# A change to a kernel

A Trainium2 kernel in raw Bass. Each change is traced through the code before it is run; then its result is given, and at the end why.

## The inputs

The reference program's inputs, by name, type and shape:

~~~text
x: float32 [8, 256, 512]
ctx_2048: float32 [8, 256, 512]
L0_xattn_gamma: float32 []
L0_ffn_gate_up_packed: int32 [2816, 64]
L0_ffn_gate_up_scales: float16 [4, 2816]
L0_ffn_down_packed: int32 [512, 176]
L0_ffn_down_scales: float16 [11, 512]
L1_xattn_Wq: float32 [512, 512]
L1_xattn_bq: float32 [512]
L1_xattn_Wkv: float32 [512, 1024]
L1_xattn_bkv: float32 [1024]
L1_xattn_Wp: float32 [512, 512]
L1_xattn_bp: float32 [512]
L1_ffn_w1: float32 [2048, 512]
L1_ffn_b1: float32 [2048]
L1_ffn_w2: float32 [512, 2048]
L1_ffn_b2: float32 [512]
~~~

## The kernel

This version passes the check below. Parts that the changes do not touch are left out, as marked.

~~~python
from contextlib import ExitStack
import concourse.bass as bass
from concourse import mybir
F32 = mybir.dt.float32
F16 = mybir.dt.float16
BF16 = mybir.dt.bfloat16
I16 = mybir.dt.int16
I32 = mybir.dt.int32
ALU = mybir.AluOpType
ACT = mybir.ActivationFunctionType
AX = mybir.AxisListType
P = 128
B, SEQ, DM = 8, 256, 512
TOK = B * SEQ
NT = TOK // P
CH = DM // P
D0 = 32
HT = P // D0
H1, D1 = 16, 32
FI = 1408
FG = FI // P
FF = 2048
FC = FF // P
TC = 512
NTC = TOK // TC
TPC = TC // P
WS = 8
WP = FF * DM // P // WS
LN_EPS = 1e-5
RMS_EPS = 1e-6
Q_EPS = 1e-8
ROUND = 1.5 * 2.0 ** 23
# ... lines 33 to 38 stand in the diff
class Counter:
    def __init__(self, eng, sem, base=0):
        self.eng, self.sem, self.base, self.n = eng, sem, base, 0
    def count(self, ins):
        ins.then_inc(self.sem, 1)
        self.n += 1
        return self.base + self.n
    def link(self, ins):
        self.eng.wait_ge(self.sem, self.count(ins))
def wait(eng, sem, n):
    if not isinstance(n, int) or n > 0:
        eng.wait_ge(sem, n)
def wait_before(eng, sem, n, passed):
    wait(eng, sem, n)
    if not isinstance(n, int):
        eng.sem_inc(passed, 1)
def in_pairs(eng, turn, first, last):
    with eng.Fori(first // 2, last // 2) as i:
        turn(2 * i, 0)
        turn(2 * i + 1, 1)
def newton(v, own, ve, y, t):
    own.link(v.tensor_tensor(t, y, y, ALU.mult))
    own.link(v.tensor_tensor(t, t, ve, ALU.mult))
    own.link(v.tensor_scalar(t, t, -0.5, 1.5, ALU.mult, ALU.add))
    own.link(v.tensor_tensor(y, y, t, ALU.mult))
def inverse_root(v, own, ve, y, t):
    own.link(v.tensor_scalar(y.bitcast(I32), ve.bitcast(I32), 1, None, ALU.logical_shift_right))
    own.link(v.tensor_scalar(y.bitcast(I32), y.bitcast(I32), -1.0, ROOT_GUESS, ALU.mult, ALU.add))
    for _ in range(3):
        newton(v, own, ve, y, t)
def normaliser(v, own, env):
    mv, ve, tmp, rstd, stats = (env[n] for n in ("mv", "norm_ve", "norm_tmp", "rstd", "stats"))
    for t in range(NT):
        last = own.count(v.bn_aggr(mv[:, t, :], stats[:, t, :]))
    v.wait_ge(own.sem, last)
    own.link(v.tensor_scalar(ve[:, :], mv[:, :, 1], LN_EPS, None, ALU.add))
    inverse_root(v, own, ve[:, :], rstd[:, :], tmp[:, :])
def build(nc, x_in, ctx_in, ctxT_in, gamma_in, gu_in, gus_in, dn_in, dns_in, wq_in, bq_in, wkv_in,
          bkv_in, wp_in, bp_in, w1_in, b1_in, w2_in, b2_in, out):
    with ExitStack() as ctx:
        def sb(name, shape, dt):
            return ctx.enter_context(nc.sbuf_tensor(name, shape, dt))
        env = dict(nc=nc)
        env["x_sb"] = sb("x_sb", [P, NT, DM], F32)
        env["id_f"] = sb("id_f", [P, P], F32)
        env["id_b"] = sb("id_b", [P, P], BF16)
# ... lines 85 to 94 left out
        env["w_gu"] = ffn.enter_context(nc.sbuf_tensor("w_gu", [P, CH, 2 * FI], F16))
        env["gu_loaded"] = [ffn.enter_context(nc.semaphore(f"gu_loaded{g}")) for g in range(CH)]
        mix_rows(env, x_in, ctx_in, ctxT_in, gu_in)
        gated_ffn(env, gus_in, dn_in, dns_in)
        ffn.close()
        env["KT"] = sb("KT", [P, H1, TOK], BF16)
        words = flat(env["KT"][:, :, :]).bitcast(F32)
        env["w_raw"] = [words[:, 0:CH * FF], words[:, CH * FF:2 * CH * FF]]
        env["w_sums"] = sb("w_sums", [P, 2 * WS], F32)
        with ExitStack() as att:
            def asb(name, shape, dt):
                return att.enter_context(nc.sbuf_tensor(name, shape, dt))
            env["V"] = asb("V", [P, H1, NT, D1], BF16)
            env["v_scale"] = asb("v_scale", [P, CH], F32)
            keys_values(env, ctxT_in, wkv_in, bkv_in)
# ... lines 110 to 116 stand in the diff
def constants(env, gamma_in):
    nc, gamma = env["nc"], env["gamma"]
    with ExitStack() as ctx:
        g_loaded = ctx.enter_context(nc.semaphore("g_loaded"))
        blank = ctx.enter_context(nc.semaphore("blank"))
        numbered = ctx.enter_context(nc.semaphore("numbered"))
        part, shift = env["part"], env["shift"]
        block = ctx.enter_context(nc.Block())
        @block.vector
        def _(v):
            v.wait_ge(numbered, 1)
            v.tensor_scalar(shift[:, :], part[:, :], 7, 2, ALU.bitwise_and,
                            ALU.logical_shift_left).then_inc(numbered, 1)
            v.wait_ge(numbered, 2)
            v.tensor_scalar(shift[:, :], shift[:, :], 28, None, ALU.bitwise_xor)
        @block.sync
        def _(sp):
            sp.dma_start(gamma[:, :], gamma_in.partition_broadcast(P)).then_inc(g_loaded, 16)
            sp.wait_ge(g_loaded, 16)
        @block.gpsimd
        def _(pool):
            pool.iota(part[:, :], pattern=[[0, 1]], base=0, channel_multiplier=1).then_inc(numbered, 1)
            pool.memset(env["ones_f"][:, :], 1.0)
            pool.memset(env["id_f"][:, :], 0.0).then_inc(blank, 1)
            pool.memset(env["id_b"][:, :], 0.0).then_inc(blank, 1)
            pool.wait_ge(blank, 2)
            for m in (env["id_f"], env["id_b"]):
                pool.affine_select(out=m[:, :], in_=m[:, :], compare_op=ALU.not_equal, fill=1.0, base=0,
                                   pattern=[[-1, P]], channel_multiplier=1)
def mix_rows(env, x_in, ctx_in, ctxT_in, gu_in):
    nc, x_sb, gamma, id_b = env["nc"], env["x_sb"], env["gamma"], env["id_b"]
# ... lines 148 to 150 left out
    with ExitStack() as ctx:
        def sb(name, shape, dt):
            return ctx.enter_context(nc.sbuf_tensor(name, shape, dt))
        def pb(name, shape, dt):
            return ctx.enter_context(nc.psum_tensor(name, shape, dt))
        def sem(name):
            return ctx.enter_context(nc.semaphore(name))
        xs = [sb(f"xs{i}", [P, HT, DM], F32) for i in range(2)]
        cs = [sb(f"cs{i}", [P, HT, DM], F32) for i in range(2)]
        qs = [sb(f"qs{i}", [P, HT, DM], F16) for i in range(2)]
        ks = [sb(f"ks{i}", [P, HT, DM], F16) for i in range(2)]
        vs = [sb(f"vs{i}", [P, LC, HT, P], F32) for i in range(2)]
        q_hi = sb("q_hi", [P, HT, DM], F16)
        k_hi = sb("k_hi", [P, HT, DM], F16)
# ... lines 165 to 178 left out
        prob = sb("prob", [P, 4, DM], F32)
        weighed = [sb(f"weighed{i}", [P, DM], F32) for i in range(2)]
        e_sums = [sb(f"e_sums{i}", [P, DM], F32) for i in range(2)]
        rinv = sb("rinv", [P, DM], F32)
        psS = [pb(f"psS{i}", [P, DM], F32) for i in range(2)]
        psT = [pb(f"psT{i}", [P, DM], F32) for i in range(2)]
        psO = [pb(f"psO{i}", [P, DM], F32) for i in range(2)]
        psM = pb("psM", [3, NU, P], BF16)
        blank, masks, x_loaded, x_rest = (sem(f"m_{n}") for n in ("blank", "masks", "x_loaded", "x_rest"))
        x_in_s, c_in_s, v_in_s = ([sem(f"m_{n}_in{i}") for i in range(2)] for n in "xcv")
        sp_passed, pool_passed, dve_passed = sem("m_sp_passed"), sem("m_pool_passed"), sem("m_dve_passed")
# ... lines 190 to 194 left out
        scored, maxed = sem("m_scored"), sem("m_maxed")
        parts_ready, turned, mrow_ready = sem("m_parts"), sem("m_turned"), sem("m_mrow")
        tscored, exped, pv_done = sem("m_tscored"), sem("m_exped"), sem("m_pv_done")
        o_read, inverted, mixed_s, added = sem("m_o_read"), sem("m_inverted"), sem("m_mixed"), sem("m_added")
        block = ctx.enter_context(nc.Block())
        def rows4(src, j):
            return src[bass.ds(j * P, P), :].rearrange("(h d) c -> d h c", d=D0)
        @block.sync
        def _(sp):
            def fetch(j, b):
                wait(sp, q_ready, j - 1)
                wait_before(sp, k_ready, j - 1, sp_passed)
                xr, cr = rows4(x_in, j), rows4(ctx_in, j)
                for r in range(4):
                    sp.dma_start(xs[b][r * D0:(r + 1) * D0, :, :], xr).then_inc(x_in_s[b], 16)
                for r in range(4):
                    sp.dma_start(cs[b][r * D0:(r + 1) * D0, :, :], cr).then_inc(c_in_s[b], 16)
            def fetch_v(j, b):
                wait_before(sp, pv_done, NU * (j - 1), sp_passed)
# ... lines 214 to 216 left out
            def turn(j, b):
                fetch(j, b)
                fetch_v(j - 1, 1 - b)
# ... lines 220 to 234 left out
        def _(pool):
            pool.memset(q_lo[:, :], 0.0).then_inc(blank, 1)
            pool.memset(k_lo[:, :], 0.0).then_inc(blank, 1)
# ... lines 238 to 241 left out
            pool.wait_ge(blank, 2)
# ... lines 243 to 248 left out
            def keys(j, b):
# ... lines 250 to 253 left out
            def finish(j, b):
                pool.wait_ge(inverted, HT * (j + 1))
                pool.tensor_tensor(weighed[b][:, :], weighed[b][:, :], rinv[:, :], ALU.mult).then_inc(mixed_s, 1)
                wait_before(pool, mixed_s, j + 1, pool_passed)
                xt = flat(x_sb[:, :, :])[:, bass.ds(j * DM, DM)]
                pool.tensor_tensor(xt, xt, weighed[b][:, :], ALU.add).then_inc(added, 1)
            def turn(j, b):
                keys(j + 1, 1 - b)
                finish(j - 1, 1 - b)
# ... lines 263 to 272 left out
        def _(act):
# ... lines 274 to 278 left out
            def exp(j, n):
                g = NU * j + n
                act.wait_ge(tscored, g + 1)
                wait(act, pv_done, g - 3)
                act.activation(prob[:, n % 4, :], psT[n % 2][:, :], ACT.Exp,
                               scale=float(D0) ** -0.5).then_inc(exped, 1)
# ... lines 285 to 430 left out
            def score(j, b, n):
                h, c = n // LC, n % LC
                g = NU * j + n
                if n == 0:
                    pe.wait_ge(q_ready, j + 1)
                    pe.wait_ge(k_ready, j + 1)
                wait(pe, maxed, g - 1)
                pe.matmul(psS[n % 2][:, :], qs[b][:, h, c * P:(c + 1) * P], ks[b][:, h, :],
                          start=True, stop=True).then_inc(scored, 1)
# ... lines 440 to 450 left out
            def weigh(j, b, n):
                h, c = n // LC, n % LC
                if n == 0:
                    pe.wait_ge(v_in_s[b], 32 * (j - b) + 64)
                pe.wait_ge(exped, NU * j + n + 1)
                if c == 0:
                    wait(pe, o_read, 2 * (HT * j + h - 1))
                pe.matmul(psO[h % 2][:, :], vs[b][:, c, h, :], prob[:, n % 4, :],
                          start=(c == 0), stop=(c == LC - 1)).then_inc(pv_done, 1)
# ... lines 460 to 465 left out
            def turn(j, b):
                for n in range(NU):
                    tscore(j, b, n)
                    if FIRST <= n < FIRST + NU // 2:
                        score(j + 1, 1 - b, 2 * (n - FIRST))
                        score(j + 1, 1 - b, 2 * (n - FIRST) + 1)
                    if n:
                        weigh(j, b, n - 1)
                turn_maxima(j + 1)
                weigh(j, b, NU - 1)
# ... lines 476 to 492 left out
def gated_ffn(env, gus_in, dn_in, dns_in):
    nc, x_sb, id_f, mv, rstd = (env[n] for n in ("nc", "x_sb", "id_f", "mv", "rstd"))
    with ExitStack() as ctx:
        def sb(name, shape, dt):
            return ctx.enter_context(nc.sbuf_tensor(name, shape, dt))
        def pb(name, shape, dt):
            return ctx.enter_context(nc.psum_tensor(name, shape, dt))
        def sem(name):
            return ctx.enter_context(nc.semaphore(name))
# ... lines 502 to 512 left out
        junk = sb("g_junk", [P, DM], BF16)
# ... lines 514 to 522 left out
        block = ctx.enter_context(nc.Block())
# ... lines 524 to 530 left out
        def _(sp):
            sp.dma_start(gu_half[:, :, :], gus_in).then_inc(scales_loaded, 16)
            sp.dma_start(raw_dn[:, :, :], dn_in.rearrange("(g p) n -> p g n", p=P)).then_inc(dn_loaded, 16)
            sp.dma_start(flat(dn_scale[:, :, :]), dns_in.partition_broadcast(P)).then_inc(dn_loaded, 16)
        @block.gpsimd
        def _(pool):
            def turn(t, last=False):
                for p in range(FG):
                    m = FG * t + p
                    for i in SIDES:
                        a, b = part_sum[0][i][p % 3], part_sum[1][i][p % 3]
                        pool.wait_ge(folded, 4 * m + 2 * i + 2)
                        pool.tensor_tensor(a[:, :], a[:, :], b[:, :], ALU.add).then_inc(totalled, 1)
            over_chunks(pool, turn)
# ... lines 545 to 674 left out
            def transpose(t, k):
                pe.wait_ge(xn_ready, TPC * t + k + 1)
                wait(pe, xT_ready, TPC * t + k - 1)
                for c in range(CH):
                    last = pe.transpose(psX[k % 2][:, c, :], xn[k][:, c * P:(c + 1) * P], id_f[:, :])
                last.then_inc(turned, 1)
# ... lines 681 to 709 left out
def keys_values(env, ctxT_in, wkv_in, bkv_in):
    nc, KT, V, v_scale, id_f, id_b = (env[n] for n in ("nc", "KT", "V", "v_scale", "id_f", "id_b"))
    with ExitStack() as ctx:
        def sb(name, shape, dt):
            return ctx.enter_context(nc.sbuf_tensor(name, shape, dt))
        def pb(name, shape, dt):
            return ctx.enter_context(nc.psum_tensor(name, shape, dt))
        def sem(name):
            return ctx.enter_context(nc.semaphore(name))
        w = sb("k_w", [P, CH, 2 * DM], F32)
        bias = sb("k_bias", [P, 2 * DM], F32)
# ... lines 721 to 726 left out
        scale, inv = sb("k_scale", [P, H1], F32), sb("k_inv", [P, H1], F32)
# ... lines 728 to 735 left out
        psT = [pb(f"k_psT{i}", [P, H1, P], BF16) for i in range(2)]
        psA = pb("k_psA", [P, CH, P], F32)
        w_in, b_in, blank, row_ready, pool_scaled = (sem(f"k_{n}") for n in ("w_in", "b_in", "blank", "row_ready",
                                                                            "pool_scaled"))
        wv_in, v_sized, norm_own = sem("k_wv_in"), sem("k_v_sized"), sem("k_norm_own")
        c_in = [sem(f"k_c_in{i}") for i in range(2)]
        sp_passed, act_passed, dve_passed = (sem(f"k_{n}_passed") for n in ("sp", "act", "dve"))
# ... lines 743 to 746 left out
        block = ctx.enter_context(nc.Block())
# ... lines 748 to 750 left out
            def fetch(t, b):
                wait_before(sp, v_done, t - 1, sp_passed)
                src = ctxT_in[:, bass.ds(t * P, P)].rearrange("(c p) n -> p c n", p=P)
                sp.dma_start(cT[b][:, :, :], src).then_inc(c_in[b], 16)
# ... lines 755 to 761 left out
        def _(pool):
            for b in range(2):
                pool.memset(parts[b][:, :, 3, :], 0.0).then_inc(blank, 1)
            pool.wait_ge(row_ready, 1)
            for t in range(1, NT, 2):
                pool.tensor_tensor(vf[:, t, :], vf[:, t, :], inv_row[:, :], ALU.mult).then_inc(pool_scaled, 1)
# ... lines 768 to 841 left out
        def _(pe):
            def multiply(t, b, first=False):
                pe.wait_ge(c_in[b], 8 * (t - b) + 16)
                wait(pe, k_read, t)
                for c in range(CH):
                    mm = pe.matmul(psK[:, :], cT[b][:, c, :], w[:, c, 0:DM], start=(c == 0), stop=(c == CH - 1))
                mm.then_inc(k_done, 1)
# ... lines 849 to 851 left out
                for c in range(CH):
                    mm = pe.matmul(psV[:, :], cT[b][:, c, :], w[:, c, DM:], start=(c == 0), stop=(c == CH - 1))
                mm.then_inc(v_done, 1)
            def transpose(t, b):
                pe.wait_ge(parts_ready, t + 1)
                wait(pe, kt_ready, t - 1)
                for h in range(H1):
                    tr = pe.transpose(psT[b][:, h, :], parts[b][:, h, :, :].rearrange("p a b -> p (a b)"),
                                      id_b[:, :])
                tr.then_inc(turned, 1)
            def turn(t, b):
                multiply(t, b)
                transpose(t - 1, 1 - b)
            pe.wait_ge(w_in, 16)
            pe.wait_ge(blank, 2)
# ... lines 867 to 871 left out
            for c in range(CH):
                tr = pe.transpose(psA[:, c, :], vabs[:, c * P:(c + 1) * P], id_f[:, :])
            tr.then_inc(abs_turned, 1)
            pe.wait_ge(diag_ready, CH)
            for c in range(CH):
                mm = pe.matmul(psA[:, c, :], env["ones_f"][:, :], diag[:, c, :], start=True, stop=True)
            mm.then_inc(spread, 1)
def queries(env, wq_in, bq_in):
    nc, x_sb, mv, rstd, QO, q_scale, id_f, id_b = (env[n] for n in (
        "nc", "x_sb", "mv", "rstd", "QO", "q_scale", "id_f", "id_b"))
    with ExitStack() as ctx:
        def sb(name, shape, dt):
            return ctx.enter_context(nc.sbuf_tensor(name, shape, dt))
        def pb(name, shape, dt):
            return ctx.enter_context(nc.psum_tensor(name, shape, dt))
        def sem(name):
            return ctx.enter_context(nc.semaphore(name))
        w = sb("q_w", [P, CH, DM], F32)
        bias = sb("q_bias", [P, DM], F32)
# ... lines 891 to 894 left out
        scale, inv = sb("q_sc", [P, H1], F32), sb("q_inv", [P, H1], F32)
        psX = [pb(f"q_psX{i}", [P, CH, P], F32) for i in range(2)]
        psQ = [pb(f"q_psQ{i}", [P, DM], F32) for i in range(2)]
        psT = [pb(f"q_psT{i}", [P, H1, P], BF16) for i in range(2)]
        w_in, blank = sem("q_w_in"), sem("q_blank")
        act_passed, dve_passed = sem("q_act_passed"), sem("q_dve_passed")
        (xn_ready, turned, xT_ready, q_done, own_s, copied, rows_turned, stored) = (
            sem(f"q_{n}") for n in ("xn", "turned", "xT", "done", "own", "copied", "rows", "stored"))
        block = ctx.enter_context(nc.Block())
        heads = (P, H1, D1)
        @block.sync
        def _(sp):
            sp.dma_start(w[:, :, :], wq_in.rearrange("(c p) n -> p c n", p=P)).then_inc(w_in, 16)
            sp.dma_start(bias[:, :], bq_in.partition_broadcast(P)).then_inc(w_in, 16)
        @block.gpsimd
        def _(pool):
            for b in range(2):
                pool.memset(copies[b][:, :, 3, :], 0.0).then_inc(blank, 1)
        @block.vector
        def _(v):
            def normalise(t, b):
                if not isinstance(t, int) or t >= 2:
                    wait_before(v, turned, t - 1, dve_passed)
                v.tensor_scalar(xn[b][:, :], flat(x_sb[:, :, :])[:, bass.ds(t * DM, DM)],
                                flat(mv[:, :, :])[:, bass.ds(2 * t, 1)], rstd[:, bass.ds(t, 1)],
                                ALU.subtract, ALU.mult).then_inc(xn_ready, 1)
            def turn(t, b, more=True):
                own = Counter(v, own_s, 7 * t)
                v.wait_ge(q_done, t + 1)
                own.link(v.tensor_tensor(q[:, :], psQ[b][:, :], bias[:, :], ALU.add))
                if more:
                    normalise(t + 2, b)
                q3 = q[:, :].rearrange("p (h d) -> p h d", d=D1)
                own.link(v.tensor_reduce(scale[:, :], q3, AX.X, ALU.max, apply_absolute_value=True))
                own.link(v.tensor_scalar(scale[:, :], scale[:, :], float(D1) ** -0.5 / 127.0, Q_EPS,
                                         ALU.mult, ALU.max))
                own.count(v.tensor_scalar(q_scale[:, bass.ds(t * H1, H1)], scale[:, :], 1.0, None, ALU.mult))
                own.link(v.reciprocal(inv[:, :], scale[:, :]))
                own.link(v.tensor_scalar(inv[:, :], inv[:, :], float(D1) ** -0.5, None, ALU.mult))
                own.link(v.tensor_tensor(q3, q3, inv[:, :].unsqueeze(2).to_broadcast(heads), ALU.mult))
                wait(v, rows_turned, t - 1)
                v.tensor_scalar(copies[b][:, :, 0:3, :], q3.unsqueeze(2).to_broadcast((P, H1, 3, D1)),
                                ROUND, ROUND, ALU.add, ALU.subtract).then_inc(copied, 1)
                v.wait_ge(copied, t + 1)
            v.wait_ge(w_in, 32)
            v.wait_ge(blank, 2)
# ... lines 941 to 945 left out
            turn(NT - 2, 0, more=False)
            turn(NT - 1, 1, more=False)
        @block.scalar
        def _(act):
            def transposed(t, b):
                act.wait_ge(turned, t + 1)
                wait(act, q_done, t - 1)
                act.activation(xT[b][:, :, :], psX[b][:, :, :], ACT.Copy).then_inc(xT_ready, 1)
            def store(t, b):
                wait_before(act, rows_turned, t + 1, act_passed)
                act.activation(flat(QO[:, :, :])[:, bass.ds(t * H1 * P, H1 * P)], flat(psT[b][:, :, :]),
                               ACT.Copy).then_inc(stored, 1)
            def turn(t, b):
                transposed(t + 2, b)
                store(t, b)
# ... lines 961 to 968 left out
        def _(pe):
            def transpose(t, b):
                pe.wait_ge(xn_ready, t + 1)
                wait(pe, xT_ready, t - 1)
                for c in range(CH):
                    tr = pe.transpose(psX[b][:, c, :], xn[b][:, c * P:(c + 1) * P], id_f[:, :])
                tr.then_inc(turned, 1)
            def multiply(t, b):
                pe.wait_ge(xT_ready, t + 1)
                wait(pe, own_s, 7 * (t - 2) + 1)
                for c in range(CH):
                    mm = pe.matmul(psQ[b][:, :], xT[b][:, c, :], w[:, c, :], start=(c == 0), stop=(c == CH - 1))
                mm.then_inc(q_done, 1)
            def rows(t, b):
                pe.wait_ge(copied, t + 1)
                wait(pe, stored, t - 1)
                for h in range(H1):
                    tr = pe.transpose(psT[b][:, h, :], copies[b][:, h, :, :].rearrange("p a b -> p (a b)"),
                                      id_b[:, :])
                tr.then_inc(rows_turned, 1)
            def turn(t, b, more=True):
                multiply(t + 1, 1 - b)
                if more:
                    transpose(t + 2, b)
                rows(t, b)
            pe.wait_ge(w_in, 32)
            pe.wait_ge(blank, 2)
            transpose(0, 0)
            transpose(1, 1)
            multiply(0, 0)
            turn(0, 0)
            turn(1, 1)
            in_pairs(pe, turn, 2, NT - 2)
# ... lines 1002 to 1012 stand in the diff
            return ctx.enter_context(nc.sbuf_tensor(name, shape, dt))
        def pb(name, shape, dt):
# ... lines 1015 to 1187 stand in the diff
        def sb(name, shape, dt):
            return ctx.enter_context(nc.sbuf_tensor(name, shape, dt))
        def pb(name, shape, dt):
            return ctx.enter_context(nc.psum_tensor(name, shape, dt))
        def sem(name):
            return ctx.enter_context(nc.semaphore(name))
        w, bias = sb("p_w", [P, CH, DM], F32), sb("p_bias", [P, DM], F32)
        inv = sb("p_inv", [P, NT * H1], F32)
        o = [sb(f"p_o{i}", [P, DM], F32) for i in range(2)]
        oT = [sb(f"p_oT{i}", [P, CH, P], F32) for i in range(2)]
        psX = [pb(f"p_psX{i}", [P, CH, P], F32) for i in range(2)]
        psY = [pb(f"p_psY{i}", [P, DM], F32) for i in range(2)]
        junk = sb("p_junk", [P, WP], BF16)
        w_loaded, w_summed = sem("p_w_loaded"), sem("p_w_summed")
        w_in, own_s, biased, o_ready, turned, oT_ready, y_done, added = (
            sem(f"p_{n}") for n in ("w_in", "own", "biased", "o_ready", "turned", "oT_ready", "y_done", "added"))
        words = flat(env["KT"][:, :, :]).bitcast(F32)
        act_passed = sem("p_act_passed")
        dve_passed, after_s, norm_own = sem("p_dve_passed"), sem("p_after"), sem("p_norm_own")
        block = ctx.enter_context(nc.Block())
        Of = QO[:, :, :].rearrange("p t n -> p (t n)").bitcast(F32)
        OW = P // 2
        @block.sync
        def _(sp):
            sp.dma_start(w[:, :, :], wp_in.rearrange("(c p) n -> p c n", p=P)).then_inc(w_in, 16)
            sp.dma_start(bias[:, :], bp_in.partition_broadcast(P)).then_inc(w_in, 16)
            for raw, w_dram in zip(env["w_raw"], (w1_in, w2_in)):
                sp.dma_start(raw.rearrange("p (c n) -> p c n", n=w_dram.shape[1]),
                             w_dram.rearrange("(c p) n -> p c n", p=P)).then_inc(w_loaded, 16)
        @block.vector
        def _(v):
# ... lines 1219 to 1225 stand in the diff
            def turn(t, b, more=True):
                xt = flat(x_sb[:, :, :])[:, bass.ds(t * DM, DM)]
                v.tensor_tensor(xt, xt, bias[:, :], ALU.add).then_inc(biased, 1)
                if more:
                    divide(t + 2, b)
                v.wait_ge(biased, t + 1)
                v.wait_ge(y_done, t + 1)
                v.tensor_tensor(xt, xt, psY[b][:, :], ALU.add).then_inc(added, 1)
# ... lines 1234 to 1240 stand in the diff
            turn(0, 0)
            turn(1, 1)
            in_pairs(v, turn, 2, NT - 2)
            turn(NT - 2, 0, more=False)
            turn(NT - 1, 1, more=False)
            v.wait_ge(after_s, NT)
            normaliser(v, Counter(v, norm_own), env)
        @block.scalar
        def _(act):
            def scaled(t, b):
                act.wait_ge(turned, t + 1)
                wait(act, y_done, t - 1)
                for c in range(CH):
                    act.activation(oT[b][:, c, :], psX[b][:, c, :], ACT.Copy,
                                   scale=v_scale[:, c:c + 1]).then_inc(oT_ready, 1)
            def scaled_and_sum(t, b):
                scaled(t, b)
                for i in range(2):
                    at = 2 * (t - NT // 2) + i
                    if not isinstance(at, int) or at > 0:
                        wait_before(act, w_summed, at, act_passed)
                    act.activation(junk[:, :], words[:, bass.ds(at * WP, WP)], ACT.Abs,
                                   accum_out=env["w_sums"][:, bass.ds(at, 1)]).then_inc(w_summed, 1)
# ... lines 1264 to 1271 left out
        def _(pe):
            def transpose(t, b):
                pe.wait_ge(o_ready, t + 1)
                wait(pe, oT_ready, CH * (t - 1))
                for c in range(CH):
                    tr = pe.transpose(psX[b][:, c, :], o[b][:, c * P:(c + 1) * P], id_f[:, :])
                tr.then_inc(turned, 1)
            def multiply(t, b):
                pe.wait_ge(oT_ready, CH * (t + 1))
                wait(pe, added, t - 1)
                for c in range(CH):
                    mm = pe.matmul(psY[b][:, :], oT[b][:, c, :], w[:, c, :], start=(c == 0), stop=(c == CH - 1))
                mm.then_inc(y_done, 1)
            def turn(t, b):
                multiply(t, b)
                transpose(t + 2, b)
# ... lines 1288 to 1295 left out
def ternary_ffn(env, b1_in, b2_in, out):
    nc, x_sb, id_f, mv, rstd = env["nc"], env["x_sb"], env["id_f"], env["mv"], env["rstd"]
    with ExitStack() as ctx:
        def sb(name, shape, dt):
            return ctx.enter_context(nc.sbuf_tensor(name, shape, dt))
        def pb(name, shape, dt):
            return ctx.enter_context(nc.psum_tensor(name, shape, dt))
        def sem(name):
            return ctx.enter_context(nc.semaphore(name))
        w1q = sb("t_w1q", [P, CH, FF], F16)
        w2q = sb("t_w2q", [P, FC, DM], F16)
        sums, scale, inv = (sb(f"t_{n}", [P, 2], F32) for n in ("sums", "scale", "inv"))
# ... lines 1308 to 1310 left out
        xT = [sb(f"t_xT_{n}", [P, CH, TC], F16) for n in ("hi", "lo")]
        h = [sb(f"t_h{i}", [P, TC], F32) for i in range(2)]
        hT = [sb(f"t_hT_{n}", [P, FC, TC], F16) for n in ("hi", "lo")]
        psX = [pb(f"t_psX{i}", [P, CH, P], F32) for i in range(2)]
        psH = [pb(f"t_psH{i}", [P, TC], F32) for i in range(2)]
        psY = [pb(f"t_psY{i}", [P, DM], F32) for i in range(2)]
        b_in, sp_passed, out_s = sem("t_b_in"), sem("t_sp_passed"), sem("t_out")
        summed, totalled, own_s, w1_ready, w2_ready = (sem(f"t_{n}") for n in ("summed", "totalled", "own",
                                                                            "w1_ready", "w2_ready"))
        (xn_ready, turned, hi_ready, xT_ready, upped, h_ready, h_hi, h_split, y_done, biased, added) = (
            sem(f"t_{n}") for n in ("xn", "turned", "xhi", "xT", "upped", "h", "h_hi", "h_split", "y_done",
                                    "biased", "added"))
        block = ctx.enter_context(nc.Block())
        def over_chunks(eng, turn):
# ... lines 1325 to 1329 left out
        def _(sp):
            sp.dma_start(b1[:, :], b1_in).then_inc(b_in, 16)
            sp.dma_start(b2[:, :], b2_in.partition_broadcast(P)).then_inc(b_in, 16)
            def store(j):
                wait_before(sp, added, j + 1, sp_passed)
                sp.dma_start(out[bass.ds(j * P, P), :],
                             flat(x_sb[:, :, :])[:, bass.ds(j * DM, DM)]).then_inc(out_s, 16)
            with sp.Fori(0, NT) as j:
                store(j)
            sp.wait_ge(out_s, 16 * NT)
        @block.vector
        def _(v):
            def normalise(t):
                for k in range(TPC):
                    wait(v, turned, TPC * t - TPC + 1 + k)
                    at = t * TPC + k
                    v.tensor_scalar(xn[k][:, :], flat(x_sb[:, :, :])[:, bass.ds(at * DM, DM)],
                                    flat(mv[:, :, :])[:, bass.ds(2 * at, 1)], rstd[:, bass.ds(at, 1)],
                                    ALU.subtract, ALU.mult).then_inc(xn_ready, 1)
            def scales():
                v.reduce_sum(sums[:, :], env["w_sums"][:, :].rearrange("p (w s) -> p w s", s=WS),
                             AX.X).then_inc(summed, 1)
# ... lines 1352 to 1360 left out
            def low_parts(t):
                for k in range(TPC):
                    at = slice(k * P, (k + 1) * P)
# ... lines 1364 to 1366 left out
            def turn(t, first=False, last=False):
# ... lines 1368 to 1382 left out
                for k in range(TPC):
                    xt = flat(x_sb[:, :, :])[:, bass.ds((t * TPC + k) * DM, DM)]
                    v.tensor_tensor(xt, xt, b2[:, :], ALU.add).then_inc(biased, 1)
                for k in range(TPC):
                    xt = flat(x_sb[:, :, :])[:, bass.ds((t * TPC + k) * DM, DM)]
                    v.wait_ge(biased, TPC * t + k + 1)
                    v.wait_ge(y_done, TPC * t + k + 1)
                    v.tensor_tensor(xt, psY[k % 2][:, :], xt, ALU.add).then_inc(added, 1)
# ... lines 1391 to 1393 left out
            quantise(0, w1_raw, flat(w1q[:, :, :]), Counter(v, own_s, 2)).then_inc(w1_ready, 1)
# ... lines 1395 to 1401 left out
        def _(act):
# ... lines 1403 to 1409 left out
            def turn(t, last=False):
                for p in range(FC):
                    act.wait_ge(upped, FC * t + p + 1)
                    wait(act, h_split, FC * t + p - 1)
                    act.activation(h[p % 2][:, :], psH[p % 2][:, :], ACT.Gelu,
                                   bias=b1[:, p:p + 1]).then_inc(h_ready, 1)
                if not last:
                    high_parts(t + 1)
# ... lines 1418 to 1421 left out
        def _(pe):
            def transpose(t):
                for k in range(TPC):
                    pe.wait_ge(xn_ready, TPC * t + k + 1)
                    wait(pe, xT_ready, TPC * t + k - 1)
                    for c in range(CH):
                        tr = pe.transpose(psX[k % 2][:, c, :], xn[k][:, c * P:(c + 1) * P], id_f[:, :])
                    tr.then_inc(turned, 1)
            def turn(t, first=False, last=False):
                pe.wait_ge(xT_ready, TPC * (t + 1))
                for p in range(FC):
                    wait(pe, h_ready, FC * t + p - 1)
                    for c in range(CH):
                        for i in range(2):
                            mm = pe.matmul(psH[p % 2][:, :], w1q[:, c, p * P:(p + 1) * P], xT[i][:, c, :],
# ... lines 1437 to 1443 left out
                for k in range(TPC):
                    wait(pe, added, TPC * t + k - 1)
                    for f in range(FC):
                        for i in range(2):
                            mm = pe.matmul(psY[k % 2][:, :], hT[i][:, f, k * P:(k + 1) * P], w2q[:, f, :],
# ... lines 1449 to 1496 left out
~~~

## The check

Each version is built for the chip and then run in the instruction-level simulator with its race detector on. The run must end, and the outputs must be finite and agree with the reference within bounds. A version can fail by a data race, a semaphore race, a deadlock, NaN or inf, wrong values, a read of memory that it has not written, or a refusal by the build. The simulator fills memory that was never written with NaN and refuses most reads of bytes that still belong to an earlier tile.

## Change 1, to the kernel above

~~~diff
--- before.py
+++ after.py
@@ -33,6 +33,7 @@
 SIGN_AND_VALUE = 0x81C00000 - 2 ** 32
 ROOT_GUESS = float(0x5F3759DF)
 LN255 = 5.541263545158426
+SUBNORMAL = 2.0 ** -24
 LOG_SET = "natural_log_exp_and_others"
 def flat(ap):
     return ap.rearrange("p a b -> p (a b)")
@@ -110,7 +111,7 @@
             env["QO"] = asb("QO", [P, NT * H1, P], BF16)
             env["q_scale"] = asb("q_scale", [P, NT * H1], F32)
             queries(env, wq_in, bq_in)
-            env["e_sum"] = asb("e_sum", [P, NT * H1], F32)
+            env["e_sum"] = asb("e_sum", [P, NT * H1 * 2], F32)
             attend(env)
             project(env, wp_in, bp_in, w1_in, w2_in)
         ternary_ffn(env, b1_in, b2_in, out)
@@ -1002,11 +1003,13 @@
             turn(NT - 2, 0, more=False)
             rows(NT - 1, 1)
 def attend(env):
-    nc, KT, V, QO, q_scale, e_sum, id_b = (env[n] for n in ("nc", "KT", "V", "QO", "q_scale", "e_sum", "id_b"))
+    nc, KT, V, QO, q_scale, e_sum = (env[n] for n in ("nc", "KT", "V", "QO", "q_scale", "e_sum"))
     HK = TOK // 2
     KC = HK // P
     N = NT * H1
-    U = 3
+    G = 2 * N
+    NS, NP, NTR = 3, 4, 6
+    LAG = 6
     OW = P // 2
     with ExitStack() as ctx:
         def sb(name, shape, dt):
@@ -1015,173 +1018,91 @@
             return ctx.enter_context(nc.psum_tensor(name, shape, dt))
         def sem(name):
             return ctx.enter_context(nc.semaphore(name))
-        def pair(name):
-            return [sem(f"{name}{k}") for k in range(2)]
-        prob = [[sb(f"a_prob{i}{k}", [P, HK], I16) for k in range(2)] for i in range(U)]
-        probT = [sb(f"a_probT{i}", [P, KC, P], BF16) for i in range(3)]
-        vh = [sb(f"a_vh{i}", [P, NT, D1], BF16) for i in range(U)]
-        scale = [sb(f"a_scale{i}", [P, 1], F32) for i in range(U)]
-        minus_one = sb("a_minus_one", [P, 1], F32)
-        less = [sb(f"a_less{i}", [P, 1], F32) for i in range(U)]
+        prob = [sb(f"a_prob{i}", [P, HK], I16) for i in range(NP)]
+        probT = [sb(f"a_probT{i}", [P, KC, P], I16) for i in range(NTR)]
+        less = sb("a_less", [P, N], F32)
         junk = [sb(f"a_junk{k}", [P, HK], BF16) for k in range(2)]
-        low = [sb(f"a_low{i}", [P, 2], F32) for i in range(U)]
-        bias = [sb(f"a_bias{i}", [P, 1], F32) for i in range(U)]
-        sums = [sb(f"a_sums{i}", [P, 2], F32) for i in range(U)]
-        psS = [pb(f"a_psS{i}", [P, HK], F32) for i in range(3)]
-        psT = pb("a_psT", [P, KC, P], BF16)
-        psO = pb("a_psO", [P, D1], F32)
-        sp_passed, v_in, v_ready = (sem(f"a_{n}") for n in ("sp_passed", "v_in", "v_ready"))
-        scored, exped, turned, copied, weighed = (pair(f"a_{n}") for n in ("scored", "exped", "turned",
-                                                                           "copied", "weighed"))
-        lowest, biased, o_read, summed, blank = (sem(f"a_{n}") for n in ("lowest", "biased", "o_read", "summed",
-                                                                         "blank"))
+        low = [sb(f"a_low{i}", [P, 2], F32) for i in range(3)]
+        bias = [sb(f"a_bias{i}", [P, 1], F32) for i in range(3)]
+        psS = [pb(f"a_psS{i}", [P, HK], F32) for i in range(NS)]
+        psO = [pb(f"a_psO{i}", [P, DM], F32) for i in range(2)]
+        scored, lowest, biased, exped = (sem(f"a_{n}") for n in ("scored", "lowest", "biased", "exped"))
+        turned = [sem(f"a_turned{i}") for i in range(NTR)]
+        weighed, o_read, negated = sem("a_weighed"), sem("a_o_read"), sem("a_negated")
         block = ctx.enter_context(nc.Block())
-        Vf = V[:, :, :, :].rearrange("p h t d -> p (h t d)")
         KTf, QOf = flat(KT[:, :, :]), flat(QO[:, :, :])
         Of = QOf.bitcast(F32)
-        def loop(eng, turn, first, last):
-            with eng.Fori(first, last - U + 1, U) as t:
-                for i in range(U):
-                    turn(t + i, (first + i) % U)
+        def landed(g):
+            return turned[g % NTR], 16 * (g // NTR + 1)
         @block.sync
         def _(sp):
-            def fetch(t, u):
-                if not isinstance(t, int):
-                    wait_before(sp, weighed[1], t - U + 1, sp_passed)
-                sp.dma_start(flat(vh[u][:, :, :]),
-                             Vf[:, bass.ds((t % H1) * NT * D1, NT * D1)]).then_inc(v_in, 16)
-                sp.wait_ge(v_in, 16 * t + 16)
-                sp.sem_inc(v_ready, 1)
-            for u in range(U):
-                fetch(u, u)
-            loop(sp, fetch, U, N - 1)
-            wait_before(sp, weighed[1], N - U, sp_passed)
-            fetch(N - 1, (N - 1) % U)
+            for g in range(G):
+                sp.wait_ge(exped, g + 1)
+                if g >= NTR:
+                    sp.wait_ge(weighed, g - NTR + 1)
+                sp.dma_start_transpose(probT[g % NTR][:, :, :].bitcast(F16),
+                                       prob[g % NP][:, :].bitcast(F16)).then_inc(turned[g % NTR], 16)
         @block.tensor
         def _(pe):
-            def score(t, u, k):
-                if k == 0:
-                    pe.wait_ge(summed, t + 1)
-                wait(pe, *((exped[1], t - 1) if k == 0 else (exped[0], t)))
-                keys = (t % H1) * TOK + k * HK
+            def score(g):
+                i, k = g // 2, g % 2
+                if g >= NS:
+                    pe.wait_ge(exped, g - NS + 1)
+                keys = (i % H1) * TOK + k * HK
                 for c in range(HK // 512):
-                    mm = pe.matmul(psS[(2 * u + k) % 3][:, c * 512:(c + 1) * 512], QOf[:, bass.ds(t * P, P)],
-                                   KTf[:, bass.ds(keys + c * 512, 512)], start=True, stop=True)
-                mm.then_inc(scored[k], 1)
-            def transpose(t, u, k):
-                pe.wait_ge(exped[k], t + 1)
-                wait(pe, *((copied[1], t) if k == 0 else (copied[0], t + 1)))
+                    mm = pe.matmul(psS[g % NS][:, c * 512:(c + 1) * 512], QOf[:, i * P:(i + 1) * P],
+                                   KTf[:, keys + c * 512:keys + (c + 1) * 512], start=True, stop=True)
+                mm.then_inc(scored, 1)
+            def weigh(g):
+                i, k = g // 2, g % 2
+                t, h = i // H1, i % H1
+                if h == 0 and k == 0 and t >= 2:
+                    pe.wait_ge(o_read, t - 1)
+                pe.wait_ge(*landed(g))
                 for c in range(KC):
-                    tr = pe.transpose(psT[:, c, :], prob[u][k][:, c * P:(c + 1) * P].bitcast(BF16), id_b[:, :])
-                tr.then_inc(turned[k], 1)
-            def weigh(t, u, k):
-                if k == 0:
-                    pe.wait_ge(v_ready, t + 1)
-                    wait(pe, o_read, t)
-                pe.wait_ge(copied[k], t + 1)
-                for c in range(KC):
-                    mm = pe.matmul(psO[:, :], probT[(2 * u + k) % 3][:, c, :], vh[u][:, k * KC + c, :],
-                                   start=(k == 0 and c == 0), stop=(k == 1 and c == KC - 1))
-                mm.then_inc(weighed[k], 1)
-            def turn(t, u, first=False, more=2):
-                if more:
-                    score(t + 1, (u + 1) % U, 1)
-                if not first:
-                    transpose(t - 1, (u - 1) % U, 1)
-                    weigh(t - 1, (u - 1) % U, 0)
-                if more == 2:
-                    score(t + 2, (u + 2) % U, 0)
-                transpose(t, u, 0)
-                if not first:
-                    weigh(t - 1, (u - 1) % U, 1)
-            score(0, 0, 0)
-            score(0, 0, 1)
-            score(1, 1, 0)
-            turn(0, 0, first=True)
-            turn(1, 1)
-            loop(pe, turn, 2, N - 2)
-            turn(N - 2, (N - 2) % U, more=1)
-            turn(N - 1, (N - 1) % U, more=0)
-            transpose(N - 1, (N - 1) % U, 1)
-            weigh(N - 1, (N - 1) % U, 0)
-            weigh(N - 1, (N - 1) % U, 1)
+                    mm = pe.matmul(psO[t % 2][:, h * D1:(h + 1) * D1], probT[g % NTR][:, c, :].bitcast(F16),
+                                   V[:, h, k * KC + c, :], start=(k == 0 and c == 0),
+                                   stop=(k == 1 and c == KC - 1))
+                mm.then_inc(weighed, 1)
+            for g in range(G + LAG):
+                if g < G:
+                    score(g)
+                if g >= LAG:
+                    weigh(g - LAG)
         @block.vector
         def _(v):
-            def least(t, u, k):
-                v.wait_ge(scored[k], t + 1)
-                found = v.tensor_scalar(junk[k][:, :], psS[(2 * u + k) % 3][:, :], less[u][:, :], None,
-                                        ALU.mult, ALU.min, accum_out=low[u][:, k:k + 1])
-                if k:
-                    found.then_inc(lowest, 1)
-            def offset(t, u):
-                v.wait_ge(lowest, t + 1)
-                v.tensor_scalar(bias[u][:, :], low[u][:, 0:1], low[u][:, 1:2], LN255, ALU.min,
+            def least(g):
+                i, k = g // 2, g % 2
+                v.wait_ge(scored, g + 1)
+                v.tensor_scalar(junk[k][:, :], psS[g % NS][:, :], less[:, i:i + 1], None, ALU.mult, ALU.min,
+                                accum_out=low[i % 3][:, k:k + 1]).then_inc(lowest, 1)
+            def offset(i):
+                v.wait_ge(lowest, 2 * i + 2)
+                v.tensor_scalar(bias[i % 3][:, :], low[i % 3][:, 0:1], low[i % 3][:, 1:2], LN255, ALU.min,
                                 ALU.add).then_inc(biased, 1)
-            def evacuate(t, u):
-                v.wait_ge(turned[0], t + 1)
-                v.tensor_copy(probT[2 * u % 3][:, :, :], psT[:, :, :].bitcast(I16)).then_inc(copied[0], 1)
             def keep(t):
-                v.wait_ge(weighed[1], t + 1)
-                v.tensor_scalar(Of[:, bass.ds(t * OW, D1)], psO[:, :], 1.0, None, ALU.mult).then_inc(o_read, 1)
-            def turn(t, u, first=False, more=2):
-                if more:
-                    least(t + 1, (u + 1) % U, 1)
-                    offset(t + 1, (u + 1) % U)
-                if more == 2:
-                    least(t + 2, (u + 2) % U, 0)
-                evacuate(t, u)
-                if not first:
-                    keep(t - 1)
-            least(0, 0, 0)
-            least(0, 0, 1)
-            offset(0, 0)
-            least(1, 1, 0)
-            turn(0, 0, first=True)
-            turn(1, 1)
-            loop(v, turn, 2, N - 2)
-            turn(N - 2, (N - 2) % U, more=1)
-            turn(N - 1, (N - 1) % U, more=0)
-            keep(N - 1)
+                v.wait_ge(weighed, 2 * H1 * (t + 1))
+                v.tensor_copy(Of[:, t * H1 * OW:t * H1 * OW + DM], psO[t % 2][:, :]).then_inc(o_read, 1)
+            v.tensor_scalar(less[:, :], q_scale[:, :], -1.0, None, ALU.mult).then_inc(negated, 1)
+            v.wait_ge(negated, 1)
+            for i in range(N):
+                least(2 * i)
+                least(2 * i + 1)
+                offset(i)
+                if i % H1 == 6 and i > H1:
+                    keep(i // H1 - 1)
+            keep(NT - 1)
         @block.scalar
         def _(act):
-            def exp(t, u, k):
+            nc.scalar.preload_act_table_set(LOG_SET)
+            for g in range(G):
+                i, k = g // 2, g % 2
                 if k == 0:
-                    act.wait_ge(biased, t + 1)
-                act.activation(prob[u][k][:, :], psS[(2 * u + k) % 3][:, :], ACT.Exp, scale=scale[u][:, :],
-                               bias=bias[u][:, :], accum_out=sums[u][:, k:k + 1]).then_inc(exped[k], 1)
-            def evacuate(t, u):
-                act.wait_ge(turned[1], t + 1)
-                act.activation(probT[(2 * u + 1) % 3][:, :, :], psT[:, :, :].bitcast(I16),
-                               ACT.Copy).then_inc(copied[1], 1)
-            def turn(t, u):
-                exp(t, u, 0)
-                exp(t, u, 1)
-                evacuate(t - 1, (u - 1) % U)
-            nc.scalar.preload_act_table_set(LOG_SET)
-            exp(0, 0, 0)
-            exp(0, 0, 1)
-            loop(act, turn, 1, N)
-            evacuate(N - 1, (N - 1) % U)
-        @block.gpsimd
-        def _(pool):
-            def total(t, u, more=True):
-                pool.wait_ge(exped[1], t + 1)
-                last = pool.tensor_tensor(e_sum[:, bass.ds(t, 1)], sums[u][:, 0:1], sums[u][:, 1:2], ALU.add)
-                if more:
-                    at = bass.ds(t + U, 1)
-                    pool.tensor_copy(scale[u][:, :], q_scale[:, at])
-                    last = pool.tensor_tensor(less[u][:, :], q_scale[:, at], minus_one[:, :], ALU.mult)
-                last.then_inc(summed, 1)
-            pool.memset(minus_one[:, :], -1.0).then_inc(blank, 1)
-            pool.wait_ge(blank, 1)
-            for u in range(U):
-                pool.tensor_copy(scale[u][:, :], q_scale[:, u:u + 1])
-                pool.tensor_tensor(less[u][:, :], q_scale[:, u:u + 1], minus_one[:, :],
-                                   ALU.mult).then_inc(summed, 1)
-            loop(pool, total, 0, N - U - 1)
-            total(N - U - 1, (N - U - 1) % U)
-            for t in range(N - U, N):
-                total(t, t % U, more=False)
+                    act.wait_ge(biased, i + 1)
+                if g >= NP:
+                    act.wait_ge(*landed(g - NP))
+                act.activation(prob[g % NP][:, :], psS[g % NS][:, :], ACT.Exp, scale=q_scale[:, i:i + 1],
+                               bias=bias[i % 3][:, :], accum_out=e_sum[:, g:g + 1]).then_inc(exped, 1)
 def project(env, wp_in, bp_in, w1_in, w2_in):
     nc, x_sb, QO, e_sum, v_scale, id_f = (env[n] for n in ("nc", "x_sb", "QO", "e_sum", "v_scale", "id_f"))
     with ExitStack() as ctx:
@@ -1219,7 +1140,7 @@
             def divide(t, b):
                 if not isinstance(t, int) or t >= 2:
                     wait_before(v, turned, t - 1, dve_passed)
-                src = Of[:, bass.ds(t * H1 * OW, H1 * OW)].rearrange("p (h n) -> p h n", n=OW)[:, :, 0:D1]
+                src = Of[:, bass.ds(t * H1 * OW, DM)].rearrange("p (h d) -> p h d", d=D1)
                 v.tensor_tensor(o[b][:, :].rearrange("p (h d) -> p h d", d=D1), src,
                                 inv[:, bass.ds(t * H1, H1)].unsqueeze(2).to_broadcast((P, H1, D1)),
                                 ALU.mult).then_inc(o_ready, 1)
@@ -1234,7 +1155,10 @@
                 wait_before(v, added, t + 1, dve_passed)
                 v.bn_stats(flat(env["stats"][:, :, :])[:, bass.ds(t * 6, 6)], xt).then_inc(after_s, 1)
             own = Counter(v, own_s)
-            own.link(v.reciprocal(inv[:, :], e_sum[:, :]))
+            halves = e_sum[:, :].rearrange("p (n k) -> p n k", k=2)
+            own.link(v.tensor_tensor(inv[:, :], halves[:, :, 0], halves[:, :, 1], ALU.add))
+            own.link(v.tensor_scalar(inv[:, :], inv[:, :], SUBNORMAL, None, ALU.mult))
+            own.link(v.reciprocal(inv[:, :], inv[:, :]))
             divide(0, 0)
             divide(1, 1)
             v.wait_ge(w_in, 32)
~~~

### Trace

1. Hunks in order.
- `SUBNORMAL = 2.0 ** -24` is new.
- `e_sum` grows to [P, 512] F32.
- `attend` drops `id_b` and sets N=256, G=512, NS=3, NP=4, NTR=6, LAG=6. Its buffers become `prob`x4, `probT`x6 (I16), `less` [P,256], `low`x3, `bias`x3, `psS`x3 and `psO`x2. `vh`, `scale`, `sums`, `minus_one` and `psT` go.
- SP issues 512 DMA transposes. PE, DVE and ACT run unrolled, and the Pool block is gone.
- In `project`, `divide` reads `Of` compactly, and `inv` comes from two halves times 2^-24.

2. PSUM. `psS` is 1024 fp32 = 4096 B = 2 banks, three of them 6 banks. `psO` is 512 fp32 = 1 bank, two of them 2 banks. The total is 8 of 8, which fits exactly. Each matmul writes 512 or 32 columns inside one bank.

3. SBUF. New attend bytes: `prob` 8192, `probT` 12288, `less` 1024, `junk` 4096, `low` 24, `bias` 12 = 25636. The old set was 12288+6144+3072+4096+88 = 25688. With `e_sum` at 2048, attend holds 27684 beyond `QO` and `q_scale`. The earlier `queries` phase stands on the same base without `e_sum`: `w` 8192, `bias` 2048, two `xn` 4096, two `xT` 4096, `q` 2048, two `copies` 8192, small 128 = 28800. Some of those declarations are left out, but their uses give the shapes. Attend stays under a peak that already fits; `project` (about 21.5 KB plus 2 KB) does too.

4. `psS` reuse. `score(g)` waits `exped >= g-2`, so exp(g-3) is done. Is least(g-3) also done? For i, exp(2i) waits `biased >= i+1`; `offset(i)` waits `lowest >= 2i+2`, covering both leasts; exp(2i+1) follows on the in-order ACT queue. At g=3, exp(0) is done, which implies least(0) and least(1). At g=511 it is exp(508), hence least(508). ACT's read also follows the score through `scored`, `lowest` and `biased`, and no two engines meet in one bank.

5. Small vectors.
- `low[i%3]`: least(2i+6) waits `scored >= 2i+7`; that score waited for exp(2i+3), which came after offset(i+1).
- `bias[i%3]`: offset(i+3) needs scored 2i+8, which needs exp(2i+4), so both readers of bias i are finished.
- `junk[k]`: offset(i) waits for both leasts before the next pair.
- `less` is written once and then `v.wait_ge(negated, 1)`, so the same-engine scalar read is not stale.
- `low` to `offset` also has its wait; the Trainium skill's VectorE page says a same-engine read-after-write needs one.

6. `prob` slots. exp(g) for g>=4 waits `landed(g-4)`, that is `turned[(g-4)%6] >= 16*((g-4)//6+1)`. For g=4 that is turned[0]>=16; for g=511, g-4=507, turned[3]>=16*85. The DMA's read of slot g%4 is complete, and SP waited `exped >= g-3` before it.

7. `probT` slots and DMA counts. Can two DMAs share a `turned` semaphore in flight, so that partial engine increments fill a wait? DMA g>=6 waits `weighed >= g-5`, so weigh(g-6) is done, and weigh(g-6) waited the full count of DMA g-6. One is in flight per semaphore; the DMA page of the Trainium skill requires the full 16, and every wait is a full multiple. ACT's wait for DMA g-4 cannot meet DMA g+2's increments, since that DMA needs exped g+3, after ACT's wait. All transposes issue from SP, one stream, so the two-stream corruption does not apply.

8. Deadlock, early trips. PE: score 0..5 with exped up to 3, then iteration 6: score(6) needs exped 4, then weigh(0) needs DMA 0. exp(0) needs scores 0 and 1, which need nothing. score(2i+1) needs exp(2i-2), and score(2i+2) needs exp(2i-1); both precede the pair they feed. exp(g) needs DMA g-4, which needs weigh(g-10), issued at PE iteration g-4. PE at iteration g-4 needs exp(g-7). The dependencies always go back.

9. Deadlock through `keep`. At i=22, DVE has passed scored 46 and waits weighed 32; weigh(31) is in PE iteration 37, before score(45). PE's weigh(64) at iteration 70 waits `o_read >= 1`, from keep(0) at i=22 (g=45). At i=246 keep(14) runs, weighed 480, PE iteration 485 against score(493). The final keep(15) waits 512, reached at iteration 517. For t=15, the PE waits o_read 14, from keep(13) at i=230. No cycle.

10. Accumulation in `psO`. Sixteen heads share one bank, and each `start=True` clears the bank's bits. Does a later head break an earlier sum? Order is h,k=0 then h,k=1 then h+1, so the earlier group has finished; only bits are cleared, not data. `keep(t)` reads bank t%2 while the PE fills the other, and t+2 waits for o_read.

11. `QO` overwrite. `keep(t)` writes words 1024t..1024t+511, which are `QO` rows 16t..16t+7. Their scores precede weighed 32(t+1) on the in-order PE. `divide` reads the same 512 words as (h d), matching `psO` columns h*32+d. The addresses agree.

12. Values. `prob` holds integers 0..255; read as F16 those bits are n*2^-24. Is the scale undone? `inv` = 1/((sum0+sum1)*2^-24), with sum about 255 or more, so the reciprocal is finite. `halves` columns 2i and 2i+1 are g=2i and 2i+1. Each of the three `inv` steps is linked. Keys p of chunk c match `V[:, h, k*KC+c, :]`, given a blockwise transposed [P, KC, P] output; the builder's code for that is not printed.

13. Legality. The transpose has 2-byte dtype, 128 partitions, SBUF destination and an HWDGE engine, as required. The matmul takes F16 stationary with BF16 moving; the Trainium skill does not say this is barred, nor that fp16 subnormals are flushed. Neither doubt becomes a failure from printed lines. `V` is written in an earlier block and only read here, so dropping `vh` loses no wait.

14. Weighing. No race, cycle or unwritten read appears. The riskiest new access is the SP transpose into `probT[g % NTR]`, closed by `sp.wait_ge(weighed, g - NTR + 1)` and the full-count `landed` waits. What remains is the builder's block layout, the mixed dtype and subnormal handling. The forecast is that the version should pass.

Verdict before the run: it passes the check (chance of passing: 77 in 100).

### Result

The version passed the check. It also gave the right result on a Trainium2 chip.

## Why change 1 passed

A near version failed with a data race:

~~~text
RaceCondition: Single-core race (core 0)
WRITE(a_junk) without proper synchronization with prior op WRITE(a_junk) which is DVE instruction #1531, but this WRITE is only synchronized with DVE instructions through #1530.
[cut]
~~~

From that version to this one:

~~~diff
--- before.py
+++ after.py
@@ -1009,6 +1009,6 @@
     N = NT * H1
     G = 2 * N
-    NS, NP, NTR = 3, 5, 6
-    LAG = 7
+    NS, NP, NTR = 3, 4, 6
+    LAG = 6
     OW = P // 2
     with ExitStack() as ctx:
@@ -1022,5 +1022,5 @@
         probT = [sb(f"a_probT{i}", [P, KC, P], I16) for i in range(NTR)]
         less = sb("a_less", [P, N], F32)
-        junk = sb("a_junk", [P, HK], BF16)
+        junk = [sb(f"a_junk{k}", [P, HK], BF16) for k in range(2)]
         low = [sb(f"a_low{i}", [P, 2], F32) for i in range(3)]
         bias = [sb(f"a_bias{i}", [P, 1], F32) for i in range(3)]
@@ -1075,5 +1075,5 @@
                 i, k = g // 2, g % 2
                 v.wait_ge(scored, g + 1)
-                v.tensor_scalar(junk[:, :], psS[g % NS][:, :], less[:, i:i + 1], None, ALU.mult, ALU.min,
+                v.tensor_scalar(junk[k][:, :], psS[g % NS][:, :], less[:, i:i + 1], None, ALU.mult, ALU.min,
                                 accum_out=low[i % 3][:, k:k + 1]).then_inc(lowest, 1)
             def offset(i):
~~~

The place most easily broken is `junk`, a scratch output that no instruction reads. `least(2 * i)` and `least(2 * i + 1)` run back to back on DVE, and the second waits only `v.wait_ge(scored, g + 1)`, which PE increments. Nothing orders it after the first write. With `junk[k]` the two write different buffers. A buffer comes round one pair later, after `offset(i)` has run `v.wait_ge(lowest, 2 * i + 2)`, which counts both leasts: least(2) and least(3) follow the wait for 2, and least(510) and least(511) follow the wait for 510.

The near version had one `junk`, written as `junk[:, :]`. Its message names a write of `a_junk` against a prior write by DVE #1531, with synchronisation only through #1530. The pair is likely the even and odd least of one row block, since the next pair is covered by `offset`. The `NP` and `LAG` edits do not touch this.

The rule, from the message, is that two DVE instructions that write the same bytes need a wait or an explicit drain between them. The Trainium skill's VectorE page states it for read-after-write only. Harm to values on a chip is not shown and unlikely, because `junk` is never read.

The kernel before the change also had two `junk` buffers and the `lowest` wait in its `offset`.

The trace in hindsight. Step 5 decided it for the shown fault: "offset(i) waits for both leasts before the next pair" is the line that protects `junk` from one pair to the next, though it did not say that the two leasts inside a pair are unordered and need separate buffers. Recounts agree: 8 PSUM banks, 25636 and 25688 bytes, turned[3] at 16*85, weighed 480 at PE iteration 485. Step 3 rested on left-out declarations in `queries`. Step 12 assumed the blockwise transposed layout, and step 13 left F16 against BF16 and fp16 subnormals open. The pass and the right chip result settle these three for these inputs, and the build settles the space.

To carry over. When a change issues DVE instructions back to back with a throwaway output beside `accum_out`, check that each scratch buffer's previous write is covered by a same-engine wait before it is written again, even though nothing reads it.
